# A change to a kernel

A Trainium2 kernel in Tile for eight cores. Each change is traced through the code before it is run; then its result is given, and at the end why.

## The inputs

From the reference program:

~~~python
kernel_name = 'mk_hybrid_d1_jaxref_r8_d49a73'
~~~

The reference program's inputs, by name, type and shape, before any split over the cores:

~~~text
L0_attn_a_x: bfloat16 [1, 1024, 256]
L0_attn_a_Wq: bfloat16 [256, 256]
L0_attn_a_bq: bfloat16 [256]
L0_attn_a_Bq: bfloat16 [16, 256]
L0_attn_a_Aq: bfloat16 [256, 16]
L0_attn_a_Wk: bfloat16 [256, 256]
L0_attn_a_bk: bfloat16 [256]
L0_attn_a_Bk: bfloat16 [16, 256]
L0_attn_a_Ak: bfloat16 [256, 16]
L0_attn_a_Wv: bfloat16 [256, 256]
L0_attn_a_bv: bfloat16 [256]
L0_attn_a_Bv: bfloat16 [16, 256]
L0_attn_a_Av: bfloat16 [256, 16]
L0_attn_a_Wo: bfloat16 [256, 256]
L0_attn_a_bo: bfloat16 [256]
L0_attn_a_Bo: bfloat16 [16, 256]
L0_attn_a_Ao: bfloat16 [256, 16]
L0_attn_b_Wqkv: bfloat16 [256, 16, 48]
L0_attn_b_bqkv: bfloat16 [16, 48]
L0_attn_b_Wout: bfloat16 [16, 16, 256]
L0_attn_b_bout: bfloat16 [256]
L0_ffn_w1: bfloat16 [1024, 256]
L0_ffn_b1: bfloat16 [1024]
L0_ffn_w2: bfloat16 [256, 1024]
L0_ffn_b2: bfloat16 [256]
~~~

## The kernel

This version passes the check below.

~~~python
from concourse import mybir
import concourse.bass as bass
from concourse.masks import make_identity
F32 = mybir.dt.float32
BF = mybir.dt.bfloat16
H16 = mybir.dt.float16
AF = mybir.ActivationFunctionType
ALU = mybir.AluOpType
AX = mybir.AxisListType
ET = mybir.EngineType
ALL = [list(range(8))]
C8 = ("core_a", "core_b", "hbm")
EXPSET = "natural_log_exp_and_others"
def input_shard_spec():
    spec = {f"L0_attn_a_W{n}": (C8, None) for n in "qkv"}
    spec |= {f"L0_attn_a_A{n}": (C8, None) for n in "qkv"}
    spec |= {f"L0_attn_a_b{n}": (C8,) for n in "qkv"}
    spec["L0_ffn_w1"] = (C8, None)
    spec["L0_ffn_w2"] = (None, C8)
    return spec
def kernel(tc, ins, outs):
    with tc.sbuf_pool(name="sb", bufs=1) as sb, tc.sbuf_pool(name="wk", bufs=2) as wk, tc.psum_pool(name="ps", bufs=1) as ps:
        body(tc, ins, outs, sb, wk, ps)
def body(tc, ins, outs, sb, wk, ps):
    nc = tc.nc
    out = outs[0]
    x = ins["L0_attn_a_x"][0]
    a = lambda k: ins["L0_attn_a_" + k]
    b = lambda k: ins["L0_attn_b_" + k]
    f = lambda k: ins["L0_ffn_" + k]
    S_ = lambda shape, dt=F32, nm="S": ps.tile(shape, dt, tag="S", bufs=2, name=nm)
    U_ = lambda shape, dt=F32, nm="U": ps.tile(shape, dt, tag="U", bufs=3, name=nm)
    V_ = lambda shape, dt=F32, nm="V": ps.tile(shape, dt, tag="V", bufs=1, name=nm)
    PE, ACT, DVE, POOL = nc.tensor, nc.scalar, nc.vector, nc.gpsimd
    xs = [sb.tile([128, k, 256], BF, name=f"x{c}") for c, k in enumerate((2, 2, 4))]
    xtile = lambda n: xs[min(n // 2, 2)][:, n % 2 if n < 4 else n - 4]
    astk = sb.tile([96, 48], BF, name="astk")
    wstk = sb.tile([96, 256], BF, name="wstk")
    bstk = sb.tile([48, 256], BF, name="bstk")
    bqk = sb.tile([128, 2], BF, name="bqk")
    bv1 = sb.tile([128, 32], BF, name="bv1")
    w1s = sb.tile([128, 256], BF, name="w1s")
    w2s = sb.tile([128, 2, 128], BF, name="w2s")
    wof = sb.tile([128, 2, 256], BF, name="wof")
    bof = sb.tile([128, 256], BF, name="bof")
    aos = sb.tile([128, 2, 16], BF, name="aos")
    b1r = sb.tile([128, 128], BF, name="b1r")
    br = sb.tile([128, 256], BF, name="br")
    bvr = sb.tile([128, 128], BF, name="bvr")
    wv = sb.tile([128, 2, 16, 16], BF, name="wv")
    wout = sb.tile([128, 2, 256], BF, name="wout")
    xo = sb.tile([128, 256], BF, name="xo")
    idb = sb.tile([128, 128], BF, name="idb")
    xv = x.rearrange("(p n) d -> p n d", n=8)
    sem = {k: tc.alloc_semaphore("ld_" + k) for k in ("w", "a", "b", "x0", "x1", "x2", "f", "o", "m")}
    sched = tc.manual_schedule(engines={ET.PE, ET.Activation, ET.DVE, ET.Pool})
    with sched:
        DVE.memset(astk[:], 0.0)
        warm = sb.tile([128, 512], H16, name="warm")
        DVE.memset(warm[:], 0.0)
        DVE.memset(b1r[:], 0.0)
        DVE.memset(br[:], 0.0)
        DVE.memset(bof[:], 0.0)
        DVE.memset(bvr[:], 0.0)
        DVE.memset(bqk[:], 0.0)
        for r in (32, 96):
            DVE.memset(bqk[r : r + 1, 1:2], 1.0)
        with tc.tile_critical(name="loads", done={
            (sem["w"], 96): [wstk, bstk], (sem["a"], 48): [astk], (sem["b"], 80): [bqk, bv1],
            (sem["x0"], 16): [xs[0]], (sem["x1"], 16): [xs[1]], (sem["x2"], 16): [xs[2]],
            (sem["f"], 32): [w1s, w2s], (sem["o"], 48): [wof, bof, aos],
            (sem["m"], 16 * 8): [b1r, br, bvr, wv, wout],
        }):
            sy = nc.sync
            def ldx(c):
                sy.dma_start(out=xs[c][:], in_=xv[:, 2 * c : 2 * c + (2, 2, 4)[c], :]).then_inc(sem[f"x{c}"], 16)
            for i, n in enumerate("qkv"):
                POOL.dma_start(out=astk[32 * i : 32 * i + 32, 16 * i : 16 * i + 16], in_=a("A" + n)[:, :]).then_inc(sem["a"], 16)
            for c in range(3):
                ldx(c)
            for i, n in enumerate("qkv"):
                sy.dma_start(out=wstk[32 * i : 32 * i + 32, :], in_=a("W" + n)[:, :]).then_inc(sem["w"], 16)
            for i, n in enumerate("qkv"):
                sy.dma_start(out=bstk[16 * i : 16 * i + 16, :], in_=a("B" + n)[:, :]).then_inc(sem["w"], 16)
            for i, v in enumerate((a("bq"), a("bk"))):
                for h in range(2):
                    sy.dma_start(out=bqk[64 * h : 64 * h + 16, i : i + 1], in_=v[16 * h : 16 * h + 16].unsqueeze(1)).then_inc(sem["b"], 16)
            sy.dma_start(out=bv1[:], in_=a("bv")[:].unsqueeze(0).broadcast_to([128, 32])).then_inc(sem["b"], 16)
            sy.dma_start(out=w1s[:], in_=f("w1")[:, :]).then_inc(sem["f"], 16)
            sy.dma_start(out=w2s[:], in_=f("w2").rearrange("(m p) f -> p m f", p=128)).then_inc(sem["f"], 16)
            sy.dma_start(out=wof[:], in_=a("Wo").rearrange("(m p) f -> p m f", p=128)).then_inc(sem["o"], 16)
            sy.dma_start(out=bof[0:16, :], in_=a("Bo")[:, :]).then_inc(sem["o"], 16)
            sy.dma_start(out=aos[:], in_=a("Ao").rearrange("(m p) f -> p m f", p=128)).then_inc(sem["o"], 16)
            for m in range(2):
                sy.dma_start(out=wv[:, m], in_=b("Wqkv")[128 * m : 128 * m + 128, :, 32:48]).then_inc(sem["m"], 16)
            sy.dma_start(out=wout[:], in_=b("Wout").rearrange("(m h) d o -> (h d) m o", m=2)).then_inc(sem["m"], 16)
            sy.dma_start(out=b1r[0:8, :], in_=f("b1")[:].rearrange("(r f) -> r f", r=8)).then_inc(sem["m"], 16)
            for i, v in enumerate((a("bo"), f("b2"), b("bout"))):
                sy.dma_start(out=br[i : i + 1, :], in_=v[:].unsqueeze(0)).then_inc(sem["m"], 16)
            sy.dma_start(out=bvr[0:16, 0:16], in_=b("bqkv")[:, 32:48]).then_inc(sem["m"], 16)
        make_identity(nc, idb[:])
        ACT.preload_act_table_set(EXPSET)
        wt = sb.tile([128, 2, 6, 64], H16, name="wt")
        DVE.memset(wt[:], 0.0)
        mxb = sb.tile([128, 9, 128], H16, name="mxb")
        DVE.memset(mxb[:], 0.0)
        va = sb.tile([128, 8, 34], H16, name="va")
        for col in (0, 33):
            DVE.memset(va[:, :, col : col + 1], 1.0)
        def busy(k, bank=U_, rows=128):
            dm = bank([128, 512], F32, "dm")
            for _ in range(k):
                PE.matmul(dm[:], warm[0:rows, 0:128], warm[0:rows, :], start=True, stop=True)
        busy(8)
        epsb = sb.tile([128, 1], F32, name="epsb")
        DVE.memset(epsb[:], 1e-5)
        neg1 = sb.tile([128, 2, 1], F32, name="neg1")
        DVE.memset(neg1[:], -1.0)
        mone = sb.tile([128, 1], H16, name="mone")
        DVE.memset(mone[:], -1.0)
        ones = sb.tile([128, 128], H16, name="ones")
        POOL.memset(ones[:], 1.0)
        cneg = sb.tile([128, 128], H16, name="cneg")
        POOL.memset(cneg[:], -1.0 / 256.0)
        onesf = sb.tile([128, 128], F32, name="onesf")
        POOL.memset(onesf[:], 1.0 / 262144.0)
        idh = sb.tile([128, 128], H16, name="idh")
        ACT.copy(idh[:], idb[:])
        idf = sb.tile([128, 128], F32, name="idf")
        ids = sb.tile([96, 96], BF, name="ids")
        ACT.copy(ids[:], idb[0:96, 0:96])
        ACT.mul(ids[0:32, :], idb[0:32, 0:96], 0.25)
        v0 = V_([128, 512], F32, "v0")
        at_ps, wt_ps, cm_ps = v0[0:48, 0:96], v0[:, 96:288].rearrange("p (m c) -> p m c", m=2), v0[:, 288:384]
        at = sb.tile([48, 96], H16, name="at")
        wtr = sb.tile([128, 2, 96], H16, name="wtr")
        def wt1():
            PE.matmul(at_ps, astk[:], ids[:], start=True, stop=True)
            ACT.mul(at[:], at_ps, 0.5)
        def wt2():
            for m in range(2):
                PE.matmul(wt_ps[:, m], wstk[:, 128 * m : 128 * m + 128], ids[:], start=True, stop=False)
                PE.matmul(wt_ps[:, m], bstk[:, 128 * m : 128 * m + 128], at[:], start=False, stop=True)
            ACT.copy(wtr[:], wt_ps)
        def wt3():
            for m in range(2):
                PE.matmul(cm_ps, cneg[:], wtr[:, m, :], start=(m == 0), stop=(m == 1))
            g6 = lambda ap: ap.rearrange("p m (g k) -> p m g k", k=16)
            DVE.tensor_tensor(wt[:, :, :, 0:16], g6(wtr[:]), g6(cm_ps.unsqueeze(1).broadcast_to([128, 2, 96])), ALU.add)
            POOL.tensor_scalar(bqf[:, 0:1], bqk[:, 0:1], 0.25, None, ALU.mult)
            POOL.tensor_copy(bqf[:, 1:2], bqk[:, 1:2])
        bqf = sb.tile([128, 2], F32, name="bqf")
        xT = sb.tile([128, 2, 8, 128], H16, name="xT")
        dg = sb.tile([128, 8, 128], H16, name="dg")
        QT = sb.tile([128, 8, 128], H16, name="QT")
        KT = sb.tile([128, 8, 128], H16, name="KT")
        QaT = sb.tile([128, 8, 128], H16, name="QaT")
        mv = sb.tile([128, 8, 2], F32, name="mv")
        rs = sb.tile([128, 8], F32, name="rs")
        lnv = sb.tile([128, 8], F32, name="lnv")
        def stats(c):
            sts = [wk.tile([128, 6], F32, name="st", tag="st", bufs=4) for _ in range(2)]
            for j in range(2):
                n = 2 * c + j
                DVE.bn_stats(sts[j][:], xtile(n))
            for j in range(2):
                DVE.bn_aggr(mv[:, 2 * c + j, :], sts[j][:])
        def rstd(h):
            sl = slice(4 * h, 4 * h + 4)
            ACT.activation(lnv[:, sl], mv[:, sl, 1], AF.Ln, bias=epsb[:])
            ACT.activation(rs[:, sl], lnv[:, sl], AF.Exp, scale=-0.5)
        def diag(n, act):
            if act:
                ACT.activation(dg[:, n, :], idh[:], AF.Copy, scale=rs[:, n : n + 1])
            else:
                DVE.tensor_scalar(dg[:, n, :], idh[:], rs[:, n : n + 1], None, ALU.mult)
        def xTp(c):
            xp = U_([128, 2, 2, 128], F32, "xp")
            for j in range(2):
                n = 2 * c + j
                for m in range(2):
                    PE.matmul(xp[:, m, j], xtile(n)[:, 128 * m : 128 * m + 128], dg[:, n, :], start=True, stop=True)
            return xp
        def xTe(c, xp):
            ACT.copy(xT[:, :, 2 * c : 2 * c + 2], xp[:])
        def proj(bank, i, lo, hi):
            pr = bank([128, hi - lo, 128], F32, "pr")
            for m in range(2):
                PE.matmul(pr[:], wt[:, m, 2 * i : 2 * i + 2], xT[:, m, lo:hi], start=(m == 0), stop=(m == 1))
            return pr
        def proje(pr, i, lo, hi, act):
            dst = (QT, KT)[i][:, lo:hi]
            if act:
                ACT.activation(dst, pr[:], AF.Identity, bias=bqf[:, i : i + 1])
            else:
                DVE.tensor_scalar(dst, pr[:], bqf[:, i : i + 1], None, ALU.add)
        def vproj():
            v_ps = V_([128, 8, 32], F32, "v_ps")
            for n in range(8):
                for m in range(2):
                    PE.matmul(v_ps[:, n], xT[:, m, n], wt[:, m, 4:6, 0:16], start=(m == 0), stop=(m == 1))
            yield
            vt = sb.tile([128, 8, 32], F32, name="vt")
            ACT.copy(vt[:], v_ps[:])
            POOL.tensor_add(va[:, :, 1:33], vt[:], bv1[:].unsqueeze(1).broadcast_to([128, 8, 32]))
            yield
        aoT = sb.tile([128, 256], BF, name="aoT")
        POOL.memset(aoT[:], 0.0)
        def w_wo1():
            ao_ps = V_([16, 2, 128], F32, "ao_ps")
            for m in range(2):
                PE.matmul(ao_ps[:, m], aos[:, m, :], idb[:], start=True, stop=True)
            return ao_ps
        def w_wo1e(ao_ps):
            DVE.tensor_scalar(aoT[0:16, :], ao_ps[:].rearrange("p a b -> p (a b)"), 0.5, None, ALU.mult)
        def w_wo2():
            wo_ps = S_([128, 2, 256], F32, "wo_ps")
            for i in range(2):
                PE.matmul(wo_ps[:, i, :], bof[:, 128 * i : 128 * i + 128], aoT[:], start=(i == 0), stop=False)
            for i in range(2):
                for m in range(2):
                    PE.matmul(wo_ps[:, i, 128 * m : 128 * m + 128], wof[:, m, 128 * i : 128 * i + 128], idb[:], start=False, stop=(i == 1 and m == 1))
            DVE.tensor_copy(wom[:], wo_ps[:])
        stats(0)
        stats(1)
        rstd(0)
        wt1()
        busy(1)
        diag(0, True)
        diag(1, True)
        wt2()
        busy(2)
        x0 = xTp(0)
        stats(2)
        stats(3)
        diag(2, False)
        diag(3, False)
        wt3()
        x1 = xTp(1)
        busy(2, V_)
        rstd(1)
        xTe(0, x0)
        xTe(1, x1)
        for n in range(4, 8):
            diag(n, False)
        x2 = xTp(2)
        x3 = xTp(3)
        k0 = proj(S_, 1, 0, 4)
        proje(k0, 1, 0, 4, False)
        xTe(2, x2)
        k1 = proj(U_, 1, 4, 6)
        xTe(3, x3)
        q0 = proj(S_, 0, 0, 2)
        k2 = proj(U_, 1, 6, 8)
        ao_ps = w_wo1()
        proje(k1, 1, 4, 6, True)
        proje(q0, 0, 0, 2, False)
        w_wo1e(ao_ps)
        proje(k2, 1, 6, 8, True)
        pid = nc.scalar.partition_id()
        nc.scalar.dma_start(out=xo[:], in_=xv[:, bass.ds(pid, 1), :].rearrange("p o d -> p (o d)"))
        obuf = sb.tile([128, 8, 34], F32, name="obuf")
        on = sb.tile([128, 8, 2, 16], H16, name="on")
        pts = {}
        hd = lambda h: slice(64 * h, 64 * h + 64)
        def S(n, h):
            s = S_([128, 1024], F32, "s")
            for c in range(2):
                PE.matmul(s[:, 512 * c : 512 * c + 512], QT[hd(h), n, :], KT[hd(h), 4 * c : 4 * c + 4, :], start=True, stop=True)
                yield
            i = 8 + n if h and n == 0 else n
            DVE.tensor_reduce(mxb[:, i, 64 * h + 32 : 64 * h + 33], s[:], AX.X, ALU.max, negate=True)
            yield
        def tr(n, h=None, fill=0):
            qa = U_([128, 512], F32, "qa")
            for _ in range(fill):
                PE.matmul(qa[:], warm[:, 0:128], warm[:], start=True, stop=True)
            PE.matmul(qa[:, 0:128], idh[:], QT[:, n, :], start=True, stop=False)
            PE.matmul(qa[:, 0:128], mxb[:, 8 + n if h else n, :], idh[:], start=False, stop=True)
            rows = slice(0, 128) if h is None else hd(h)
            ACT.copy(QaT[rows, n, :], qa[rows, 0:128])
        def ST(n, u):
            h, c = UNITS[n][u]
            s2 = U_([128, 4, 128], F32, "s2")
            for k in range(4):
                PE.matmul(s2[:, k, :], KT[hd(h), 4 * c + k, :], QaT[hd(h), n, :], start=True, stop=True)
            pts[n, u] = s2
        H0, H1 = ((0, 0), (0, 1)), ((1, 0), (1, 1))
        UNITS = [H0 + H1] + [H1 + H0] * 7
        def both(*gens):
            for _ in zip(*gens):
                pass
        def EX(n, u):
            pt = wk.tile([128, 4, 128], H16, name="pt", tag="pt", bufs=14)
            ACT.activation(pt[:], pts[n, u][:], AF.Exp)
            pts[n, u] = pt
        last = {}
        def O_(n):
            return last[n] if n >= 6 else v1[:, n % 2, 0:34]
        def PV(n, us):
            for u in us:
                h, c = UNITS[n][u]
                for k in range(4):
                    PE.matmul(O_(n)[:, 17 * h : 17 * h + 17], pts[n, u][:, k, :], va[:, 4 * c + k, 17 * h : 17 * h + 17], start=(u == 0 and k == 0), stop=(u == 3 and k == 3))
        def fin(n):
            r = wk.tile([128, 2, 1], F32, name="r", tag="r")
            if n < 5:
                ACT.copy(obuf[:, n], O_(n))
                POOL.tensor_tensor(r[:], obuf[:, n, 0:34:33].unsqueeze(2), neg1[:], ALU.pow)
                POOL.tensor_mul(on[:, n], obuf[:, n, 1:33].rearrange("p (h d) -> p h d", h=2), r[:].broadcast_to([128, 2, 16]))
            else:
                DVE.reciprocal(r[:], O_(n)[:, 0:34:33].unsqueeze(2))
                DVE.tensor_mul(on[:, n], O_(n)[:, 1:33].rearrange("p (h d) -> p h d", h=2), r[:].broadcast_to([128, 2, 16]))
        ssum = sb.tile([128, 2], F32, name="ssum")
        ssall = sb.tile([128, 8, 2], F32, name="ssall")
        wom = sb.tile([128, 2, 256], H16, name="wom")
        tern = sb.tile([128, 2, 256], BF, name="tern")
        wmine = sb.tile([128, 2, 256], BF, name="wmine")
        wall = sb.tile([128, 8, 512], BF, name="wall")
        so = sb.tile([128, 256], H16, name="so")
        mB = sb.tile([128, 2, 256], H16, name="mB")
        bvT = sb.tile([16, 128], H16, name="bvT")
        wabs = sb.tile([128, 2, 256], BF, name="wabs")
        def w_abs():
            for i, w in ((0, w1s[:]), (1, w2s[:].rearrange("p a b -> p (a b)"))):
                POOL.tensor_scalar(wabs[:, i, :], w, 0.0, 2.0, ALU.max, ALU.mult)
        def w_sums():
            ss_ps = U_([128, 2], F32, "ss_ps")
            for i, w in ((0, w1s[:]), (1, w2s[:].rearrange("p a b -> p (a b)"))):
                for m in range(2):
                    sl = slice(128 * m, 128 * m + 128)
                    PE.matmul(ss_ps[:, i : i + 1], wabs[:, i, sl], ones[:, 0:1], start=(m == 0), stop=False)
                    PE.matmul(ss_ps[:, i : i + 1], w[:, sl], mone[:], start=False, stop=(m == 1))
            yield
            ACT.copy(ssum[:], ss_ps[:])
            with tc.collective(replica_groups=ALL, shared_outs=[ssall[:]], sems=1) as cc:
                (recv,) = cc.sems
                cc.remote_dma_broadcast_einops(ssall[:], ssum[:], remote_sem=recv, repeat="R p f -> S p R f")
                cc.wait_inc(recv, 16, acquire=[ssall[:]])
            yield
        def w_tern1():
            t_ps = U_([128, 16], F32, "t_ps")
            PE.matmul(t_ps[:], onesf[:], ssall[:].rearrange("p r t -> p (r t)"), start=True, stop=True)
            t8 = sb.tile([128, 8, 2], F32, name="t8")
            ACT.copy(t8[:].rearrange("p r t -> p (r t)"), t_ps[:])
            t4 = sb.tile([128, 4, 2], F32, name="t4")
            POOL.tensor_add(t4[:], t8[:, 0:4], t8[:, 4:8])
            t2 = sb.tile([128, 2, 2], F32, name="t2")
            POOL.tensor_add(t2[:], t4[:, 0:2], t4[:, 2:4])
            t1 = sb.tile([128, 2], F32, name="t1")
            POOL.tensor_add(t1[:], t2[:, 0], t2[:, 1])
            th = sb.tile([128, 2], F32, name="th")
            POOL.tensor_scalar(th[:], t1[:], 1e-8, 0.5, ALU.max, ALU.mult)
            nth = sb.tile([128, 2], F32, name="nth")
            POOL.tensor_scalar(nth[:], th[:], -1.0, None, ALU.mult)
            for i, w in ((0, w1s[:]), (1, w2s[:].rearrange("p a b -> p (a b)"))):
                g1 = wk.tile([128, 256], BF, name="g1", tag="g1")
                POOL.tensor_scalar(g1[:], w, th[:, i : i + 1], None, ALU.is_gt)
                g2 = wk.tile([128, 256], BF, name="g2", tag="g2")
                POOL.tensor_scalar(g2[:], w, nth[:, i : i + 1], None, ALU.is_lt)
                POOL.tensor_tensor(tern[:, i, :], g1[:], g2[:], ALU.subtract)
        def w_tern2():
            tp = S_([128, 2, 256], F32, "tp")
            for i in range(2):
                for m in range(2):
                    PE.matmul(tp[:, i, 128 * m : 128 * m + 128], tern[:, i, 128 * m : 128 * m + 128], idb[:], start=True, stop=True)
            DVE.tensor_copy(wmine[:], tp[:])
            with tc.collective(replica_groups=ALL, shared_outs=[wall[:]], sems=1) as cc:
                (recv,) = cc.sems
                cc.remote_dma_broadcast_einops(wall[:], wmine[:].rearrange("p a b -> p (a b)"), remote_sem=recv, repeat="R p f -> S p R f")
                cc.wait_inc(recv, 16, acquire=[wall[:]])
        sv = sb.tile([128, 2, 128], H16, name="sv")
        sel = sb.tile([128, 128], BF, name="sel")
        def w_sel():
            l4 = sb.tile([128, 4, 16], BF, name="l4")
            l2 = sb.tile([128, 2, 16], BF, name="l2")
            i8 = idb[:].rearrange("p (h d) -> p h d", d=16)
            POOL.tensor_add(l4[:], i8[:, 0:4], i8[:, 4:8])
            POOL.tensor_add(l2[:], l4[:, 0:2], l4[:, 2:4])
            POOL.memset(sel[:], 0.0)
            POOL.memset(sv[:], 0.0)
            POOL.tensor_add(sel[:, 0:16], l2[:, 0], l2[:, 1])
            POOL.tensor_copy(idf[:], idb[:])
        def w_b1():
            s8 = sb.tile([128, 2, 8, 16], F32, name="s8")
            s4 = sb.tile([128, 2, 4, 16], F32, name="s4")
            s2_ = sb.tile([128, 2, 2, 16], F32, name="s2_")
            POOL.tensor_add(s8[:], wv[:, :, 0:8], wv[:, :, 8:16])
            POOL.tensor_add(s4[:], s8[:, :, 0:4], s8[:, :, 4:8])
            POOL.tensor_add(s2_[:], s4[:, :, 0:2], s4[:, :, 2:4])
            POOL.tensor_add(sv[:, :, 0:16], s2_[:, :, 0], s2_[:, :, 1])
        svT = sb.tile([128, 384], H16, name="svT")
        def w_b2():
            so_ps = S_([128, 256], F32, "so_ps")
            for m in range(2):
                PE.matmul(so_ps[:], sel[:], wout[:, m, :], start=(m == 0), stop=(m == 1))
            DVE.tensor_copy(so[:], so_ps[:])
        def w_b3():
            bb = S_([128, 3, 128], F32, "bb")
            for m in range(2):
                PE.matmul(bb[:, m], sv[:, m], idh[:], start=True, stop=True)
            PE.matmul(bb[:, 2], bvr[:], ones[:], start=True, stop=True)
            DVE.tensor_copy(svT[:], bb[:].rearrange("p a b -> p (a b)"))
        def w_b4(m_ps):
            for m in range(2):
                PE.matmul(m_ps[:, m], svT[:, 128 * m : 128 * m + 128], so[:], start=True, stop=True)
            ACT.copy(mB[:], m_ps[:])
        def open_X(i):
            X = S_([128, 256], F32, "X")
            PE.matmul(X[:], idh[:, i : i + 1].broadcast_to([128, 128]), br[:], start=True, stop=False)
            return X
        def open_h():
            hp = [U_([128, 4, 128], F32, "hp") for _ in range(2)]
            for c in range(2):
                PE.matmul(hp[c][:], b1r[:], idh[:, 4 * c : 4 * c + 4].unsqueeze(2).broadcast_to([128, 4, 128]), start=True, stop=False)
            return hp
        w_sel()
        w_abs()
        both(S(0, 0), S(0, 1))
        q1 = proj(U_, 0, 2, 6)
        proje(q1, 0, 2, 6, True)
        q2 = proj(U_, 0, 6, 8)
        proje(q2, 0, 6, 8, True)
        ws = w_sums()
        next(ws)
        def unit(n, u):
            ST(n, u)
            EX(n, u)
        vp = vproj()
        next(vp)
        tr(0, 0)
        next(ws)
        next(vp)
        v1 = V_([128, 4, 128], F32, "v1")
        w_b1()
        both(S(1, 0))
        unit(0, 0)
        tr(0, 1, 1)
        s1 = S(1, 1)
        next(s1)
        unit(0, 1)
        next(s1), next(s1)
        unit(0, 2)
        s0 = S(2, 0)
        next(s0)
        ST(0, 3)
        next(s0), next(s0)
        EX(0, 3)
        w_tern1()
        tr(1, fill=1)
        both(S(2, 1))
        for n in range(1, 8):
            s0, s1 = (S(n + 2, 0), S(n + 2, 1)) if n < 6 else (iter(range(3)), iter(range(3)))
            unit(n, 0)
            next(s0)
            for _ in range(3 if n == 7 else 0):
                PE.matmul(v1[:, 2:4], warm[:, 0:128], warm[:, 0:256], start=True, stop=True)
            unit(n, 1)
            next(s0), next(s0)
            if n in (1, 2):
                tr(n + 1, fill=1)
            ST(n, 2)
            if n == 6:
                w_b2()
                tr(7)
                w_b3()
            EX(n, 2)
            if n == 7:
                PV(5, range(4))
                fin(5)
            next(s1)
            ST(n, 3)
            next(s1), next(s1)
            if 2 < n < 6:
                tr(n + 1)
            EX(n, 3)
            if n < 6:
                PV(n - 1, range(4))
                fin(n - 1)
            if n == 7:
                last[6] = S_([128, 34], F32, "o6")[:]
                PV(6, range(4))
                fin(6)
                last[7] = U_([128, 34], F32, "o7")[:]
            if n == 4:
                w_tern2()
        PV(7, range(4))
        fin(7)
        X = open_X(0)
        PE.matmul(X[:], idb[:], xo[:], start=False, stop=False)
        w_wo2()
        m_ps = U_([128, 2, 256], F32, "m_ps")
        w_b4(m_ps)
        OR = sb.tile([128, 8, 32], H16, name="OR")
        with tc.collective(replica_groups=ALL, shared_outs=[OR[:]], sems=1) as cc:
            (recv,) = cc.sems
            cc.remote_dma_broadcast_einops(OR[:], on[:].rearrange("p n h d -> p n (h d)"), remote_sem=recv, rearrange="R p S f -> S p R f")
            cc.wait_inc(recv, 16, acquire=[OR[:]])
        tpo = V_([128, 2, 128], H16, "tpo")
        ORf = OR[:].rearrange("p r c -> p (r c)")
        for m in range(2):
            PE.transpose(tpo[:, m], ORf[:, 128 * m : 128 * m + 128], idh[:])
        orT = sb.tile([128, 2, 128], H16, name="orT")
        DVE.tensor_copy(orT[:], tpo[:])
        for m in range(2):
            PE.matmul(X[:], orT[:, m], wom[:, m], start=False, stop=(m == 1))
        hp = open_h()
        def norm_T(X, i, opened=lambda Y: None, normed=lambda: None):
            Y = open_X(i)
            opened(Y)
            busy(2, V_)
            st = wk.tile([128, 6], F32, name="st2", tag="st2")
            DVE.bn_stats(st[:], X[:])
            m_ = wk.tile([128, 2], F32, name="mv2", tag="mv2")
            DVE.bn_aggr(m_[:], st[:])
            xf = wk.tile([128, 256], F32, name="xf", tag="xf")
            DVE.tensor_copy(xf[:], X[:])
            lv = wk.tile([128, 1], F32, name="lv", tag="lv")
            ACT.activation(lv[:], m_[:, 1:2], AF.Ln, bias=epsb[:])
            rr = wk.tile([128, 1], F32, name="rr", tag="rr")
            ACT.activation(rr[:], lv[:], AF.Exp, scale=-0.5)
            normed()
            PE.matmul(Y[:], idf[:], xf[:], start=False, stop=False)
            xn = wk.tile([128, 256], H16, name="xn", tag="xn")
            xt = wk.tile([128, 2, 128], H16, name="xt", tag="xt")
            tps = [V_([128, 128], H16, "tp0"), U_([128, 128], H16, "tp1")]
            for m in range(2):
                sl = slice(128 * m, 128 * m + 128)
                DVE.tensor_scalar(xn[:, sl], xf[:, sl], m_[:, 0:1], rr[:], ALU.subtract, ALU.mult)
                PE.transpose(tps[m][:], xn[:, sl], idh[:])
            for m in range(2):
                DVE.tensor_copy(xt[:, m], tps[m][:])
            return xt, Y
        def ffn(X, hp):
            xt, Y = norm_T(X, 1, normed=lambda: ACT.preload_act_table(AF.Gelu))
            g = wk.tile([128, 8, 128], H16, name="g", tag="g")
            for c in range(2):
                for m in range(2):
                    for k in range(4):
                        PE.matmul(hp[c][:, k, :], wall[:, 4 * c + k, 128 * m : 128 * m + 128], xt[:, m, :], start=False, stop=(m == 1 and k == 3))
            for c, p, q in ((0, 0, 2), (0, 2, 4), (1, 0, 2), (1, 2, 4)):
                ACT.activation(g[:, 4 * c + p : 4 * c + q, :], hp[c][:, p:q], AF.Gelu)
            for ft in range(8):
                PE.matmul(Y[:], g[:, ft, :], wall[:, ft, 256:512], start=False, stop=(ft == 7))
            return Y
        X = ffn(X, hp)
        ACT.preload_act_table_set(EXPSET)
        xt, Y = norm_T(X, 2, lambda Y: PE.matmul(Y[:], svT[:, 256:384], so[:], start=False, stop=False))
        for m in range(2):
            PE.matmul(Y[:], xt[:, m, :], mB[:, m, :], start=False, stop=(m == 1))
        hp = open_h()
        X = ffn(Y, hp)
        x4 = sb.tile([128, 256], BF, name="x4")
        DVE.tensor_copy(x4[:], X[:])
        every = sb.tile([128, 8, 256], BF, name="every")
        parts = [slice(32 * i, 32 * i + 32) for i in range(4)]
        with tc.collective(replica_groups=ALL, shared_outs=[every[p] for p in parts], sems=4) as cc:
            for p, recv in zip(parts, cc.sems):
                cc.remote_dma_broadcast_einops(every[p], x4[p, :], remote_sem=recv, repeat="R p f -> S p R f")
            for p, recv in zip(parts, cc.sems):
                cc.wait_inc(recv, 16, acquire=[every[p]])
        for i, p in enumerate(parts):
            (nc.sync, nc.scalar)[i % 2].dma_start(out=out[0].rearrange("(p n) d -> p n d", n=8)[p], in_=every[p])
~~~

## The check

Each version is built for the chip and then run in the instruction-level simulator with its race detector on. The run must end, and the outputs must be finite and agree with the reference within bounds. A version can fail by a data race, a semaphore race, a deadlock, NaN or inf, wrong values, a read of memory that it has not written, or a refusal by the build. The simulator fills memory that was never written with NaN and refuses most reads of bytes that still belong to an earlier tile. Tile gives a tile its slot at its first write; tiles of one tag take their slots in the order in which the code first writes them, while other ready work may be reordered; a deadlock over slots is found when the kernel is built. The race detector takes semaphore waits and drains, with what follows from them, as order. Queue order serves between TensorE's matmuls and transposes, except in the row-tile case below; on another engine it does not order a compute instruction's write after an earlier compute instruction's read, whatever the distance. It also counts as data races, when nothing orders them, two engines on one PSUM bank and 32-partition quadrant, reads included; two matmuls from different row tiles of one tiling mode into one bank and quadrant; and two Pool instructions in which different Q7 cores both read or both write the same 16 partitions, the cores being counted from each operand's start partition. A wait on an engine's compute instruction covers its earlier compute instructions. Most reads of SBUF or PSUM bytes last written under another tensor's name are refused, padding included.

## Change 1, to the kernel above

~~~diff
--- before.py
+++ after.py
@@ -235,14 +235,16 @@
         stats(3)
         diag(2, False)
         diag(3, False)
+        x1 = xTp(1)
+        busy(2, S_)
+        rstd(1)
+        diag(4, False)
+        diag(5, False)
         wt3()
-        x1 = xTp(1)
-        busy(2, V_)
-        rstd(1)
         xTe(0, x0)
         xTe(1, x1)
-        for n in range(4, 8):
-            diag(n, False)
+        diag(6, False)
+        diag(7, False)
         x2 = xTp(2)
         x3 = xTp(3)
         k0 = proj(S_, 1, 0, 4)
@@ -508,7 +510,7 @@
         def norm_T(X, i, opened=lambda Y: None, normed=lambda: None):
             Y = open_X(i)
             opened(Y)
-            busy(2, V_)
+            busy(2, S_)
             st = wk.tile([128, 6], F32, name="st2", tag="st2")
             DVE.bn_stats(st[:], X[:])
             m_ = wk.tile([128, 2], F32, name="mv2", tag="mv2")
~~~

### Trace

1. Hunks.
 - Prologue: `wt3()` moves from before `x1 = xTp(1)` to after `rstd(1)` and two diags. The filler `busy(2, V_)` becomes `busy(2, S_)`, moving a [128,512] F32 tile `dm` from PSUM tag V (bufs 1) to tag S (bufs 2). `diag(4)` and `diag(5)` move ahead of `wt3` and `xTe`; `diag(6)` and `diag(7)` stay after `xTe(1, x1)`. Buffers touched: `dg`, `rs`, `wt`, `bqf`, v0's `cm_ps`.
 - `norm_T`: `busy(2, V_)` becomes `busy(2, S_)`, run three times, beside S tiles X and Y.

2. PSUM space. The largest S tile is `s`, [128,1024] F32 = 4096 bytes, two banks, so S takes 4 banks; U takes 3 and V takes 1, which makes 8. `dm` is 2048 bytes, so no slot grows.

3. Does anything now read `wt` or `bqf` too early? Their first readers are `k0 = proj(S_, 1, 0, 4)` and `proje(k0, ...)`, still after `wt3()`. The columns 16:64 of each group come from `DVE.memset(wt[:], 0.0)`. `cm_ps` needs `wtr`, written in `wt2()`, which precedes. All producers still come first.

4. Could moving `rstd(1)` and the diags close a cycle among the queues? ACT runs `rstd(1)`, then `xTe(0)` and `xTe(1)`. `rstd(1)` needs `mv[:, 4:8]` from `stats(2)` and `stats(3)`, which sit on DVE before diag(2). PE runs xTp(1), which needs dg 2 and 3, then two fillers, then cm_ps. DVE runs diag 2, 3, 4, 5 and then the `wt` add; diag 4 needs rs column 4 from ACT, and ACT's predecessors need only DVE stats. Every arrow points to an earlier line. `xTp(2)` reads dg 4 and 5, `xTp(3)` reads 6 and 7, all eight written before.

5. V order in the prologue. Before: v0, dm, ao_ps. After: v0, ao_ps, v_ps, v1. ao_ps's first write follows `wt3()`, v0's last use, in the code on PE, and Tile waits for the DVE read of `cm_ps`. The move would have been awkward with `busy(2, V_)` left ahead of wt3, since V has one slot held by v0; the S tag removes that.

6. S order in the prologue: dm takes slot 0, k0 slot 1, q0 slot 0 after dm's release. dm's only accessors are its two matmuls. Then S(0,0) and S(0,1) take over once `proje` has read k0 and q0. q0 writes all of its 256 columns and `s` all 1024 before reading, so no stale bytes of dm are read.

7. `norm_T`, first call. X came from `open_X(0)` (slot a); `wo_ps` used slot b and was released by `DVE.tensor_copy(wom[:], wo_ps[:])`; `Y = open_X(1)` takes b. Now dm asks for a third S tile with two slots, both held. Is this a deadlock? X's last readers are `DVE.bn_stats(st[:], X[:])` and `DVE.tensor_copy(xf[:], X[:])`, written after busy. X's own last matmul, `stop=(m == 1)`, precedes busy on PE. DVE's bn_stats, bn_aggr and copy need that matmul and nothing from dm. So PE waits at dm, DVE finishes the copy, X is released, dm gets slot a, and PE goes on to `PE.matmul(Y[:], idf[:], xf[:], ...)`. No edge returns.

8. Is X touched after xf? `xn` and the Y matmul use xf, and `tps` uses `xn`; `ffn` passes X only to norm_T. So the release does not hang on a PE instruction behind dm.

9. Second call: X is the old Y (slot b); `open_X(2)` takes a after dm; dm then waits for b until xf is copied. The `opened` matmul reads `svT` and `so`, written long before. Third call: X in a, Y in b, dm in a. The pattern holds, and the final `x4` copy reads Y only.

10. Does dm's start=True damage Y's open group? The Trainium skill's PSUM page says first_mm clears has_written bits over the bank holding the output; X and Y lie in separate slots, hence separate banks, and dm sits in X's.

11. Bank collision: dm's write against the DVE read of X in one bank. The release makes dm wait for the copy, so they do not overlap.

12. V in norm_T: tpo, then tp0 three times; each is read by a copy (`orT` or `xt`) before the next first write. U is unchanged.

13. Weighing: no ordering fault, stale read or illegal operand was found. The riskiest access is dm in `norm_T`, with two live S tiles; `DVE.tensor_copy(xf[:], X[:])`, independent of dm, closes it at the cost of a PE stall. The forecast is a pass, the remaining doubt being the slot wait at build.

Verdict before the run: it passes the check (chance of passing: 72 in 100).

### Result

The version passed the check.

## Why change 1 passed

A near version deadlocked:

~~~text
concourse.bass_interp.DeadlockException: Deadlock detected!
Tile dm_281 (needed by I-282, InstMatmult from kernel.py::113) is waiting for a slot of tag 'V' of pool 'ps' (bufs=1); all of that tag's slots are held by v0_215.
If the tiles on a line above must be live at the same time, raise bufs= for their tag or give some of them another tag.
Core 0, ins I-283, InstMatmult from kernel.py::113 deadlocked waiting for instruction I-282, InstMatmult from kernel.py::113 to start in instruction I-283
Core 0, ins I-288, InstMatmult from kernel.py::147 deadlocked waiting for instruction I-283, InstMatmult from kernel.py::113 to start in instruction I-288
[cut]
~~~

From that version to this one:

~~~diff
--- before.py
+++ after.py
@@ -237,5 +237,5 @@
         diag(3, False)
         x1 = xTp(1)
-        busy(2, V_)
+        busy(2, S_)
         rstd(1)
         diag(4, False)
@@ -511,5 +511,5 @@
             Y = open_X(i)
             opened(Y)
-            busy(2, V_)
+            busy(2, S_)
             st = wk.tile([128, 6], F32, name="st2", tag="st2")
             DVE.bn_stats(st[:], X[:])
~~~

The easiest place to break is the filler `busy(2, ...)` in the prologue. Change 1 moves `wt3()` behind it. `wt3()` still has to write and read `cm_ps`, a slice of `v0`, so `v0` keeps the only slot of tag V (`bufs=1`) until then.

In the near version `busy(2, V_)` stood before `wt3()`. Its `dm` needed the V slot at its first write. The slot could be freed only after the two matmuls into `cm_ps` and the DVE add that reads it, and those matmuls sat later on the same TensorE queue. The message says so: `dm_281` waits for tag 'V', "held by v0_215", and I-283 waits for I-282. I-288, waiting for I-283, is likely the first `cm_ps` matmul: two fillers, two `rstd` and two `diag` instructions precede it.

`busy(2, S_)` gives `dm` a slot of tag S (`bufs=2`), which nothing has used yet. `k0` takes the second slot, and `q0` follows once `dm`'s two matmuls are done. The kernel before the change kept `busy(2, V_)` legal by calling `wt3()` first.

In `norm_T`, `X` and `Y` hold both S slots, but `DVE.tensor_copy(xf[:], X[:])` needs nothing from `dm` and frees `X`. The rule, one slot per live tile and TensorE in order, comes from the message and the code.

On a chip. No chip run of this version is shown, and a pass in the simulator leaves that open.

The trace in hindsight. The forecast was right. Step 5 decided it: with V's one slot held by `v0`, the S tag removes the wait. It called the old tag only "awkward"; the near run shows a deadlock found on `dm_281`.

Step 4 is false in "ACT's predecessors need only DVE stats". Earlier ACT lines such as `ACT.mul(at[:], at_ps, 0.5)` and `ACT.copy(wtr[:], wt_ps)` wait for TensorE matmuls. Those matmuls stand earlier in the code, so no cycle follows.

Steps 7 to 9, on three S tiles in two slots, recount correctly: `xf` frees `X` on each of the three calls. The pass settles the doubt left in step 13, the slot wait at build.

To carry over. When a consumer is moved past a filler matmul on the same TensorE queue, check whether the filler's PSUM tag has a slot that is free, or that gets freed, without any instruction queued behind the filler.
